# A change to a kernel

A Trainium2 kernel in raw Bass. Each change is traced through the code before it is run; then its result is given, and at the end why.

## The inputs

From the reference program:

~~~python
kernel_name = 'mk_xattn_ffn_d2_seqx_r4_2155e6'
~~~

The reference program's inputs, by name, type and shape:

~~~text
x: float32 [8, 256, 256]
ctx_1024: float32 [8, 256, 256]
mask_Bx1x1xS2_ff0: float32 [8, 1, 1, 256]
L0_xattn_cq_w: float32 [256, 256]
L0_xattn_cq_b: float32 [256]
L0_xattn_ck_w: float32 [256, 256]
L0_xattn_ck_b: float32 [256]
L0_xattn_cv_w: float32 [256, 256]
L0_xattn_cv_b: float32 [256]
L0_xattn_co_w: float32 [256, 256]
L0_xattn_co_b: float32 [256]
L0_xattn_co_g: float32 [256]
L0_xattn_co_be: float32 [256]
L0_xattn_sq_w: float32 [256, 256]
L0_xattn_sq_b: float32 [256]
L0_xattn_sk_w: float32 [256, 256]
L0_xattn_sk_b: float32 [256]
L0_xattn_sv_w: float32 [256, 256]
L0_xattn_sv_b: float32 [256]
L0_xattn_so_w: float32 [256, 256]
L0_xattn_so_b: float32 [256]
L0_xattn_so_g: float32 [256]
L0_xattn_so_be: float32 [256]
L0_xattn_fi_w: float32 [256, 1024]
L0_xattn_fi_b: float32 [1024]
L0_xattn_fo_w: float32 [1024, 256]
L0_xattn_fo_b: float32 [256]
L0_xattn_fo_g: float32 [256]
L0_xattn_fo_be: float32 [256]
L0_ffn_router_w: float32 [8, 256]
L0_ffn_router_b: float32 [8]
L0_ffn_experts_inter: float32 [7, 256, 1024]
L0_ffn_experts_out: float32 [7, 1024, 256]
L1_xattn_W_q: float32 [256, 256]
L1_xattn_b_q: float32 [256]
L1_xattn_W_k: float32 [256, 256]
L1_xattn_b_k: float32 [256]
L1_xattn_W_v: float32 [256, 256]
L1_xattn_b_v: float32 [256]
L1_xattn_W_o: float32 [256, 256]
L1_xattn_b_o: float32 [256]
L1_ffn_w_router: float32 [256]
L1_ffn_W1: float32 [256, 1024]
L1_ffn_b1: float32 [1024]
L1_ffn_W2: float32 [1024, 256]
L1_ffn_b2: float32 [256]
~~~

## The kernel

This version passes the check below. Parts that the changes do not touch are left out, as marked.

~~~python
from contextlib import ExitStack
import concourse.bass as bass
import numpy as np
from concourse import mybir
F32 = mybir.dt.float32
F32R = mybir.dt.float32r
U32 = mybir.dt.uint32
ACT = mybir.ActivationFunctionType
ALU = mybir.AluOpType
AX = mybir.AxisListType
P = 128
B, S, D, H = 8, 256, 256, 16
DH = D // H
NT = B * S // P
TB = S // P
KD = D // P
HG = H // 2
F = 1024
KF = F // P
NE = 7
CAP = B * S // 8
K_SELECT = S // 2
EPS = 1e-5
QSCALE = float(1.0 / np.sqrt(DH))
MASK_ROW = 3 * DH
MAX_ROW = MASK_ROW + 2
SROWS = MASK_ROW + 2
NA = 2 * B
NSET = 3
STEP, F_STEP, E_STEP, M_STEP = 8, 6, 7, 5
T_F0 = STEP * (NA + 1) + 6.5
T_E0 = T_F0 + F_STEP * (B - 1) + 23.5
T_C0 = T_E0 + E_STEP * NE + 21
T_M0 = T_C0 + STEP * (B - 1) + 18.5
(R_CV, R_CO, R_CG, R_CBE, R_SV, R_SO, R_SG, R_SBE, R_FO, R_FG, R_FBE) = range(11)
(R_LV, R_LO, R_B2, R_RT) = range(4)
SEMS = '''x_ld0 x_ld1 w_ld0 w_ld1 w_ld2 w_ld3 wraw_ld0 wraw_ld1 w_lo_s rowsF_ld rowsC_ld small_ld rowsA_ld mw_ld mask_in mask_out mask_zero zero_out
    ctx_ld ctx_hi_s x_ld2 mask_ld0 mask_ld1 mask_ld2 stk_k0 stk_k1 stk_k2 stk_q0 stk_q1 stk_q2 stk_m0 stk_m1 stk_m2
    ident_s zeros_s init_d init_p vext_s cols_s mask_s w0_hi w0_lo rw_done consts_s
    xn_var xn_ready h_ready ctx_ready hT_ps hT_hi_s hT_ready q_ps q_hi_s q_split k_ps k_hi_s k_split v_ps v_ready
    s_ps s_max mT_ps m_row st_ps exp_done pv_ps o_ev oT_ps o_norm aT_ps aT_hi_s aT_ready op_ps res_s ln_var resb_ready
    fT_ps fT_hi_s fT_ready fc1_ps gelu hid_hi hid_ready fc2_ps fres_s f_var f_sc f_nrm f_norm x_add f_var2 f_sc2 fh_ready
    lT_ps lT_hi_s lT_ready log_ps lg_done rt_e rt_exp rt_m cum_ps rt_idx scat
    ew_ld0 ew_ld1 ew_ld2 ew_ld3 xe_ld0 xe_ld1 xT_ps xT_s efc1_ps erelu efc2_ps y_ready st_y0 st_y1 kst_one
    gat_ld0 gat_ld1 gat_ld2 gat_ld3 comb_a comb_s xh_s score_s spread_s srow_ps onehot sel_ps selT_s ohT_ps ohT_s sig_t
    mfc1_ps mgelu mfc2_ps proc_s upd_ps x_out st_out dchain pchain'''.split()
class Chain:
    def __init__(self, eng, sem):
        self.eng, self.sem, self.n = eng, sem, 0
    def __call__(self, ins):
        self.n += 1
        ins.then_inc(self.sem, 1)
        self.eng.wait_ge(self.sem, self.n)
def side_by_side(*programs):
    waiting = [(next(p), n, p) for n, p in enumerate(programs)]
    while waiting:
        step, n, p = min(waiting, key=lambda w: w[:2])
        waiting.remove((step, n, p))
        try:
            waiting.append((next(p), n, p))
        except StopIteration:
            pass
def build(nc, x, ctxT, mask, wA, colA, rowA, fi, fo, fib, rw, rb, ein, eout, wC, colC, rowC, w1, w2, b1, out):
    moe_in = nc.dram_tensor("moe_in", [NE * CAP, D], F32, kind="Internal").ap()
    moe_out = nc.dram_tensor("moe_out", [NE * CAP + 1, D], F32, kind="Internal").ap()
    mask_dram = nc.dram_tensor("mask_dram", [B + 1, 2, HG, S], F32, kind="Internal").ap()
    x_t = x.rearrange("(t p) d -> p t d", p=P)
    out_t = out.rearrange("(t p) d -> p t d", p=P)
    scope = [ExitStack()]
    def sb(name, shape, dt=F32):
        return scope[-1].enter_context(nc.sbuf_tensor(name, shape, dt))
    def sem(name):
        return scope[0].enter_context(nc.semaphore(name))
    with scope[0] as root:
        ps = root.enter_context(nc.psum_tensor("ps", [P, 8 * 512], F32))
        S_PS, T_PS, PV_PS = ps[:, 0:1024], ps[:, 1024:2048], ps[:, 2048:2560]
        G = [ps[:, 2560 + 512 * i:3072 + 512 * i] for i in range(3)]
        xres = sb("xres", [P, NT, D])
        hres = sb("hres", [P, NT, D])
        lg = sb("lg", [P, NT, 8])
        ident = sb("ident", [P, P])
        half = sb("half", [P, 2])
        vext = [sb(f"vext{j}", [P, TB, H, 2 * DH]) for j in range(NSET)]
        probs = [sb(f"prob{r}", [P, 2, TB, S]) for r in range(4)]
        hT_hi, hT_lo = sb("hT_hi", [P, KD, S], F32R), sb("hT_lo", [P, KD, S], F32R)
        c_hi = [sb(f"c_hi{i}", [P, KD, S], F32R) for i in range(2)]
        c_lo = [sb(f"c_lo{i}", [P, KD, S], F32R) for i in range(2)]
        aT_hi, aT_lo = sb("aT_hi", [P, KD, S], F32R), sb("aT_lo", [P, KD, S], F32R)
        oext = sb("oext", [P, 4, S])
        attn = sb("attn", [P, TB, D])
        res = sb("res", [P, TB, D])
# ... lines 92 to 114 left out
        msum = sb("msum", [P, 8])
        wsel = sb("wsel", [P, NT, 2])
        slf = sb("slf", [P, NT, 2])
        slu = sb("slu", [P, NT, 2], U32)
        noop = sb("noop", [P, NT])
        red = sb("red", [P, NT])
        score = sb("score", [P, B, TB])
        sig = sb("sig", [P, B, TB])
        above = sb("above", [P, TB, 2])
        trank = sb("trank", [P, TB])
        def overlay(shapes):
            scope.append(ExitStack())
            tiles = [sb(*s) for s in shapes]
            scope.pop().close()
            return tiles
        KS = [P, HG, S]
# ... lines 131 to 148 left out
        W = [[(hi[:, i], lo[:, i]) for i in range(4)] for hi, lo in ((w0_hi, w0_lo), (w1_hi, w1_lo), (w0_hi, w0_lo))]
        fo_hi, fo_lo = (v[:].rearrange("p a k n -> p (a k n)").rearrange("p (k n) -> p k n", k=KF) for v in (w0_hi, w0_lo))
        sm = {k: sem(k) for k in SEMS}
        def mm3(pe, dst, lhs, rhs, first, last):
            pe.matmul(dst, lhs[0], rhs[0], start=first, stop=False)
            pe.matmul(dst, lhs[1], rhs[0], start=False, stop=False)
            return pe.matmul(dst, lhs[0], rhs[1], start=False, stop=last)
        def pe_project_T(pe, dst, w, src):
            for m in range(KD):
                for k in range(KD):
                    last = mm3(pe, dst[:, m * S:(m + 1) * S],
                               [v[:, k, m * P:(m + 1) * P] for v in w], [v[:, k, :] for v in src], k == 0, k == KD - 1)
            return last
        def pe_project(pe, dst, w, src):
            for t in range(TB):
                for k in range(KD):
                    last = mm3(pe, dst[:, t * D:(t + 1) * D],
                               [v[:, k, t * P:(t + 1) * P] for v in src], [v[:, k, :] for v in w], k == 0, k == KD - 1)
            return last
        def pe_transpose(pe, dst, src):
            for k in range(KD):
                for t in range(TB):
                    last = pe.transpose(dst[:, k * S + t * P:k * S + (t + 1) * P], src[:, t, k * P:(k + 1) * P], ident[:])
            return last
        def flat(v):
            return v.rearrange("p k s -> p (k s)")
        def hb(n):
            return hres[:, TB * (n % B):TB * (n % B) + TB, :]
        def xb(n):
            return xres[:, TB * (n % B):TB * (n % B) + TB, :]
        def used(n):
            return n // NSET + 1
        ITEMS = range(3 * B)
        CROSS, SELF, SECOND = 0, 1, 2
        def layer(n):
            return n // B
        def first_of(n):
            return 0 if n < NA else NA
        def end_of(n):
            return NA if n < NA else 3 * B
        def start_of(n):
            return STEP * n if n < NA else T_C0 + STEP * (n - NA)
        def k_bank(n):
            return G[0] if n else G[2]
        def score_pair(n, p):
            return T_PS if n == first_of(n) and p % 2 else S_PS
        PARTS = {"q": (q_parts[:, 0], q_parts[:, 0], q_parts[:, 1]), "k": (k_parts[:, 0], k_parts[:, 1], k_parts[:, 0])}
        def srows(n):
            return MASK_ROW if layer(n) == SECOND else SROWS
        def max_row(n):
            return MASK_ROW if layer(n) == SECOND else MAX_ROW
        def kv_start(n):
            return T_E0 + (n - NA + 5) * E_STEP if n in (NA, NA + 1) else start_of(n)
        def gbuf(f):
            return [probs[2 * (f % 2) + i][:].rearrange("p i t s -> p (i t s)") for i in range(2)]
        def hid(f):
            return qst[1 + f % 2], kst[1 + f % 2]
        def fT(f):
            return (hT_hi, hT_lo) if f % 2 == 0 else (c_hi[0], c_lo[0])
        LT = (c_hi[1], c_lo[1])
        def ffn_start(f):
            return T_F0 + F_STEP * f
        NCHUNK = 16
        T_CHUNK = [6 + 9 * i for i in range(8)] + [STEP * B + 30 + 9 * i for i in range(4)] + [T_E0 + 5 + 3 * i for i in range(4)]
        def chunk(i):
            if i < 4 or i >= 12:
                a, j = (1, i) if i < 4 else (2, i - 12)
                src = wA[4 + j] if i < 4 else wC[j]
                return src.rearrange("(k p) n -> p k n", p=P), flat(W[a][j][0]), flat(W[a][j][1]), QSCALE if j == 0 else 1.0
            if i < 8:
                k, half_n = (i - 4) // 2, slice(512 * (i % 2), 512 * (i % 2) + 512)
                return fi[k * P:(k + 1) * P, half_n], fi_hi[:, k, half_n], fi_lo[:, k, half_n], 1.0
            k = 2 * (i - 8)
            return fo[k * P:(k + 2) * P, :].rearrange("(k p) n -> p k n", p=P), flat(fo_hi[:, k:k + 2]), flat(fo_lo[:, k:k + 2]), 1.0
        GROUPS = [(0, 4), (4, 6), (6, 7), (7, 8)]
        def group_start(g):
            return ffn_start(GROUPS[g][1] - 1) + 15.5
        def tiles_of(g):
            return TB * GROUPS[g][0], TB * GROUPS[g][1]
        E_BUF = [0, 3, 1, 2, 0, 3, 0]
        E_USE = [E_BUF[:e].count(E_BUF[e]) for e in range(NE)]
        def expert_start(e):
            return T_E0 + E_STEP * e
        def e_weights(e):
            win, wout = ebuf[E_BUF[e]]
            return win[:].rearrange("p (k n) -> p k n", k=KD), wout[:].rearrange("p (k n) -> p k n", k=KF)
        XE = (attn, res)
        XT = [oext[:, 2 * i:2 * i + 2, :] for i in range(2)]
        YE = [flat(vext[0][:].rearrange("p t h e -> p t (h e)"))[:, 512 * i:512 * (i + 1)] for i in range(2)]
        def e_hidden(e):
            return [probs[2 * (e % 2) + i][:].rearrange("p i t s -> p (i t s)") for i in range(2)]
        def e_out(e):
            return PV_PS if e % 2 == 0 else G[2]
        def mod_start(i):
            return T_M0 + M_STEP * i
        RT = dict(wts=0, rank=128, rmask=256, tmp=384, valid=512, slotx=640, gt=768, eq=1280, pick=1792, part=1920)
        with nc.Block() as block:
            @block.sync
            def _(sp):
                def setup():
                    yield -100
                    sp.dma_start(xres[:, 0:TB, :], x_t[:, 0:TB, :]).then_inc(sm["x_ld0"], 16)
                    yield -98
                    for i in (1, 0):
                        sp.dma_start(w0_raw[i], wA[i].rearrange("(k p) n -> p k n", p=P)).then_inc(sm[f"w_ld{i}"], 16)
                    sp.dma_start(cols[:, 0:4, :], colA).then_inc(sm["cols_s"], 16)
                    sp.dma_start(cols[:, 4:6, :], colC).then_inc(sm["cols_s"], 16)
                    sp.dma_start(xres[:, TB:2 * TB, :], x_t[:, TB:2 * TB, :]).then_inc(sm["x_ld1"], 16)
                    sp.dma_start(w0_raw[2], wA[2].rearrange("(k p) n -> p k n", p=P)).then_inc(sm["w_ld2"], 16)
                    sp.dma_start(rows[:, 0:2, :], rowA[0:2].unsqueeze(0).to_broadcast([P, 2, D])).then_inc(sm["rowsA_ld"], 16)
                    sp.dma_start(w0_raw[3], wA[3].rearrange("(k p) n -> p k n", p=P)).then_inc(sm["w_ld3"], 16)
                    sp.dma_start(xres[:, 2 * TB:4 * TB, :], x_t[:, 2 * TB:4 * TB, :]).then_inc(sm["x_ld2"], 16)
                    yield 2
                    sp.dma_start(rows[:, 2:8, :], rowA[2:8].unsqueeze(0).to_broadcast([P, 6, D])).then_inc(sm["small_ld"], 16)
                    sp.dma_start(xres[:, 4 * TB:NT, :], x_t[:, 4 * TB:NT, :]).then_inc(sm["x_ld2"], 16)
                    sp.dma_start(fibc[:], fib).then_inc(sm["small_ld"], 16)
                    sp.dma_start(rbr[:], rb.to_broadcast([P, 8])).then_inc(sm["small_ld"], 16)
                    sp.dma_start(rw_raw[:], rw.rearrange("(k p) n -> p k n", p=P)).then_inc(sm["small_ld"], 16)
                    sp.dma_start(b1c[:], b1).then_inc(sm["small_ld"], 16)
                    yield 44
                    sp.wait_ge(sm["zeros_s"], 1)
                    for i in range(NE * CAP // P):
                        sp.dma_start(moe_in[i * P:(i + 1) * P, :], zeros[:]).then_inc(sm["zero_out"], 16)
                    sp.dma_start(moe_out[NE * CAP:NE * CAP + 1, :], zeros[0:1, :]).then_inc(sm["zero_out"], 16)
                    yield STEP * B + 32
                    sp.wait_ge(sm["h_ready"], B)
                    sp.dma_start(rows[:, R_CO:R_CBE + 1, :], rowA[R_FO:R_FBE + 1].unsqueeze(0).to_broadcast([P, 3, D])).then_inc(sm["rowsF_ld"], 16)
                    yield T_F0 + 8
                    sp.wait_ge(sm["h_ready"], NA)
                    sp.dma_start(rows[:, R_SV:R_SBE + 1, :], rowC.unsqueeze(0).to_broadcast([P, 4, D])).then_inc(sm["rowsC_ld"], 16)
                    yield T_E0 + 2
                    sp.wait_ge(sm["fc1_ps"], KF // 2 * B)
                    sp.dma_start(m1w[:], w1.rearrange("(k p) n -> p k n", p=P)).then_inc(sm["mw_ld"], 16)
                    sp.dma_start(m2w[:], w2.rearrange("(k p) n -> p k n", p=P)).then_inc(sm["mw_ld"], 16)
                def weights():
                    for i in range(NCHUNK):
                        yield T_CHUNK[i] - (8 if i < 12 else 3)
                        if i >= 2:
                            sp.wait_ge(sm["w_lo_s"], i - 1)
                        src = chunk(i)[0]
                        dst = wraw[i % 2][:] if 4 <= i < 8 else wraw[i % 2][:].rearrange("p (a n) -> p a n", a=KD)
                        sp.dma_start(dst, src).then_inc(sm[f"wraw_ld{i % 2}"], 16)
                def context(n):
                    yield kv_start(n) - 20 if n else -99
                    done = n if n < B else n - B
                    if done:
                        sp.wait_ge(sm["ctx_ready"], done)
                    sp.dma_start(ctx_raw[:], ctxT[n % B].rearrange("(k p) s -> p k s", p=P)).then_inc(sm["ctx_ld"], 16)
                def stack(n, which):
                    j = n % NSET
                    dst = qst[j] if which == "q" else kst[j]
                    for s in range(2):
                        for c in range(3):
                            sp.dma_start(dst[64 * s + DH * c:64 * s + DH * (c + 1), :, :].bitcast(F32), PARTS[which][c][:, s, :].bitcast(F32)).then_inc(sm[f"stk_{which}{j}"], 16)
                def stack_k(n):
                    j = n % NSET
                    yield kv_start(n) - 5 if n else -9
                    if n >= NA + NSET or NSET <= n < NA:
                        sp.wait_ge(sm["st_ps"], HG * (n - NSET + 1))
                    elif n >= NA:
                        sp.wait_ge(sm["kst_one"], n - NA + 1)
                    elif n:
                        sp.wait_ge(sm["init_p"], 2 * n)
                    else:
                        sp.wait_ge(sm["init_d"], 2)
                    sp.wait_ge(sm["k_split"], n + 1)
                    stack(n, "k")
                    if n < B + NSET:
# ... lines 317 to 323 left out
                def stack_q(n):
# ... lines 325 to 327 left out
                    if n >= NA + NSET or NSET <= n < NA:
                        sp.wait_ge(sm["st_ps"], HG * (n - NSET + 1))
                    elif n >= NA:
                        sp.wait_ge(sm["kst_one"], n - NA + 1)
                    elif n:
                        sp.wait_ge(sm["init_p"], 2 * n)
                    else:
# ... lines 335 to 341 left out
                def expert_weights(e):
                    yield (T_F0 + 2, T_F0 + 10, ffn_start(6) + 6, ffn_start(7) + 6, *(expert_start(k) + 7.5 for k in (0, 1, 4)))[e]
                    if e == 0:
                        sp.wait_ge(sm["st_ps"], HG * NA)
                    elif e == 1:
                        sp.wait_ge(sm["op_ps"], NA)
                    elif e < 4:
                        sp.wait_ge(sm["fc2_ps"], e + 5)
                    else:
# ... lines 351 to 354 left out
                def expert_tokens(e):
                    yield expert_start(e) - (4 if e < 2 else 8)
                    if e == 0:
                        sp.wait_ge(sm["scat"], 16 * 2 * NT)
                        sp.wait_ge(sm["x_add"], B)
                    if e >= 2:
                        sp.wait_ge(sm["xT_ps"], e - 1)
                    sp.dma_start(XE[e % 2][:], moe_in[e * CAP:(e + 1) * CAP, :].rearrange("(t p) d -> p t d", p=P)).then_inc(sm[f"xe_ld{e % 2}"], 16)
                def expert_store(e):
                    yield expert_start(e) + 7.8
                    sp.wait_ge(sm["y_ready"], e + 1)
                    sp.dma_start(moe_out[e * CAP:(e + 1) * CAP, :].rearrange("(t p) d -> p t d", p=P), YE[e % 2].rearrange("p (t d) -> p t d", t=TB)).then_inc(sm[f"st_y{e % 2}"], 16)
                def store(i):
                    yield mod_start(i) + 7
                    sp.wait_ge(sm["x_out"], i + 1)
                    sp.dma_start(out_t[:, TB * i:TB * (i + 1), :], xb(i)).then_inc(sm["st_out"], 16)
# ... lines 371 to 377 left out
            def _(pe):
                def source(n):
                    return (hT_hi, hT_lo) if layer(n) == SELF else (c_hi[n % 2], c_lo[n % 2])
                def queries(n):
# ... lines 382 to 385 left out
                    if n == NA:
                        pe.wait_ge(sm["k_split"], n + 2)
                    elif n in (1, NA + 1):
                        pe.wait_ge(sm["q_split"], n)
                    elif n:
                        pe.wait_ge(sm["k_split"], n)
                    if layer(n) == SELF:
# ... lines 393 to 398 left out
                    if n == 0:
                        pe.wait_ge(sm["w0_lo"], 2)
                    elif n == B:
                        pe.wait_ge(sm["w_lo_s"], 4)
                    pe_project_T(pe, G[0], W[layer(n)][0], (hT_hi, hT_lo)).then_inc(sm["q_ps"], 1)
                def keys_values(n):
                    t0, r = kv_start(n), n - first_of(n)
                    yield t0 - 7 if n else -15
                    if r >= 2:
                        pe.wait_ge(sm["m_row"], n - 1)
                    elif n == NA + 1:
                        pe.wait_ge(sm["k_split"], n)
                    elif n and n != NA:
                        pe.wait_ge(sm["q_split"], n + 1)
                    if layer(n) != SELF:
                        pe.wait_ge(sm["ctx_ready"], n + 1 if n < B else n - B + 1)
                    if n == 0:
                        pe.wait_ge(sm["w0_lo"], 1)
                    elif n == NA:
                        pe.wait_ge(sm["w_lo_s"], NCHUNK)
                    pe_project_T(pe, k_bank(n), W[layer(n)][1], source(n)).then_inc(sm["k_ps"], 1)
                    yield t0 - 4.7
                    if n == 0:
                        pe.wait_ge(sm["w0_lo"], 3)
                    elif n == NA:
                        pe.wait_ge(sm["xT_s"], 5)
                    elif n == NA + 1:
                        pe.wait_ge(sm["xT_s"], NE - 1)
                        pe.wait_ge(sm["v_ready"], n)
                    elif r <= 3:
                        pe.wait_ge(sm["v_ready"], n)
                    pe_project(pe, G[1], W[layer(n)][2], source(n)).then_inc(sm["v_ps"], 1)
                def attention(n):
                    j, t0, last_item = n % NSET, start_of(n), end_of(n)
                    for p in range(HG):
# ... lines 434 to 439 left out
                        if n == NA and p == 0:
                            pe.wait_ge(sm["erelu"], 2 * NE)
                        elif n != first_of(n) or p == HG:
                            pe.wait_ge(sm["s_max"], HG * n + p)
                        elif p >= 2:
                            pe.wait_ge(sm["s_max"], HG * n + p - 1)
                        for t in range(TB):
# ... lines 447 to 511 left out
                def ffn(f):
# ... lines 513 to 516 left out
                    if f == 0:
                        pe.wait_ge(sm["m_row"], NA - 1)
                    elif f == 1:
                        pe.wait_ge(sm["m_row"], NA)
                    pe_transpose(pe, G[0], hb(f)).then_inc(sm["fT_ps"], 1)
                    for i, pair in enumerate((S_PS, T_PS)):
                        yield t0 - 3 + 1.5 * i
                        if i == 0:
                            pe.wait_ge(sm["fT_ready"], f + 1)
                        if f:
                            pe.wait_ge(sm["gelu"], KF * (f - 1) + 4 * (i + 1))
                        elif i == 0:
                            pe.wait_ge(sm["w_lo_s"], 8)
                            pe.wait_ge(sm["s_max"], HG * NA)
# ... lines 531 to 584 left out
                def expert(e):
# ... lines 586 to 589 left out
                    if e == 0:
                        pe.wait_ge(sm["lT_ready"], B)
                    elif e >= 5:
                        pe.wait_ge(sm["v_ready"], NA + e - 4)
                    else:
                        pe.wait_ge(sm["xT_s"], e)
                    pe_transpose(pe, G[1], XE[e % 2]).then_inc(sm["xT_ps"], 1)
                    for i, pair in enumerate((S_PS, T_PS)):
                        yield t0 + 1.7 * i
                        if i == 0:
# ... lines 600 to 610 left out
                    for t in range(TB):
                        for k in range(KF):
                            yield t0 + 3.4 + 1.7 * t
                            if t == 0 and k % 4 == 0:
                                pe.wait_ge(sm["erelu"], 2 * e + k // 4 + 1)
                                if k == 0 and e == 0:
                                    pe.wait_ge(sm["fres_s"], B)
                                elif k == 0 and e == 1:
                                    pe.wait_ge(sm["rt_idx"], len(GROUPS))
                                elif k == 0:
                                    pe.wait_ge(sm["y_ready"], e - 1)
                            last = pe.matmul(dst[:, t * D:(t + 1) * D], hidden[k // 4][:, (k % 4) * S + t * P:(k % 4) * S + (t + 1) * P],
# ... lines 623 to 635 left out
                    yield t0 - 3
                    pe.wait_ge(sm["onehot"], i + 1)
                    if i:
                        pe.wait_ge(sm["selT_s"], i)
                    else:
                        pe.wait_ge(sm["s_max"], HG * 3 * B)
                    for k in range(KD):
                        for t in range(TB):
                            last = pe.matmul(S_PS[:, k * P:(k + 1) * P], hb(i)[:, t, k * P:(k + 1) * P], oh[:, t, :], start=(t == 0), stop=(t == TB - 1))
                    last.then_inc(sm["sel_ps"], 1)
                    if i:
                        pe.wait_ge(sm["ohT_s"], i)
                    for t in range(TB):
                        last = pe.transpose(S_PS[:, 512 + t * P:512 + (t + 1) * P], oh[:, t, :], ident[:])
                    last.then_inc(sm["ohT_ps"], 1)
                    yield t0
                    pe.wait_ge(sm["selT_s"], i + 1)
                    if i == 0:
                        pe.wait_ge(sm["mw_ld"], 32)
                        pe.wait_ge(sm["exp_done"], HG * 3 * B)
                    for m in range(KF):
                        if i and m % 4 == 0:
                            pe.wait_ge(sm["mgelu"], KF * (i - 1) + m + 4)
                        for k in range(KD):
                            last = pe.matmul(T_PS[:, m * P:(m + 1) * P], m1w[:, k, m * P:(m + 1) * P], selT[:, k, :], start=(k == 0), stop=(k == KD - 1))
                        if m % 4 == 3:
                            last.then_inc(sm["mfc1_ps"], 1)
                    yield t0 + 2.5
                    if i:
                        pe.wait_ge(sm["x_out"], i)
                    else:
                        pe.wait_ge(sm["o_ev"], 4 * 3 * B)
                    for k in range(KF):
                        pe.wait_ge(sm["mgelu"], KF * i + k + 1)
                        last = pe.matmul(PV_PS[:, 0:D], mg[:, i % 2, k, :], m2w[:, k, :], start=(k == 0), stop=(k == KF - 1))
                    last.then_inc(sm["mfc2_ps"], 1)
                    yield t0 + 5.2
                    pe.wait_ge(sm["proc_s"], i + 1)
                    pe.wait_ge(sm["ohT_s"], i + 1)
                    for t in range(TB):
                        last = pe.matmul(PV_PS[:, t * D:(t + 1) * D], ohT[:, t, :], proc[:], start=True, stop=True)
                    last.then_inc(sm["upd_ps"], 1)
                side_by_side(*(queries(n) for n in ITEMS), *(keys_values(n) for n in ITEMS), *(attention(n) for n in ITEMS),
                             *(ffn(f) for f in range(B)), *(route(g) for g in range(len(GROUPS))), *(expert(e) for e in range(NE)),
                             *(mod(i) for i in range(B)))
            @block.scalar
            def _(act):
                def setup():
                    yield -100
                    act.dma_start(mrow, mask).then_inc(sm["mask_in"], 16)
                    yield -96
                    act.wait_ge(sm["ctx_ld"], 16)
                    act.activation(c_hi[0][:], ctx_raw[:], ACT.Copy).then_inc(sm["ctx_hi_s"], 1)
                    for i, at in ((1, -95), (0, -94), (2, -60), (3, -30)):
                        yield at
                        act.wait_ge(sm[f"w_ld{i}"], 16)
                        act.activation(w0_hi[:, i], w0_raw[i], ACT.Copy, scale=QSCALE if i == 0 else 1.0).then_inc(sm["w0_hi"], 1)
                def mask_rows():
                    yield -93
                    act.wait_ge(sm["mask_s"], 1)
                    for c in range(2):
                        act.dma_start(mask_dram[0:B, c], mhl[:, c, :].bitcast(F32).unsqueeze(1).to_broadcast([B, HG, S])).then_inc(sm["mask_out"], 16)
                    yield -20
                    act.wait_ge(sm["zeros_s"], 1)
                    act.dma_start(mask_dram[B], zeros[0:2, :].unsqueeze(1).to_broadcast([2, HG, S])).then_inc(sm["mask_zero"], 16)
                def high(n, which, at):
                    part, col, bank = (q_parts, 2 * layer(n), G[0]) if which == "q" else (k_parts, 2 * layer(n) + 1, k_bank(n))
                    yield at
                    if n == 0 and which == "k":
                        act.wait_ge(sm["cols_s"], 35)
                    if n == NA and which == "k":
                        act.wait_ge(sm["rt_idx"], len(GROUPS))
                    act.wait_ge(sm[f"{which}_ps"], n + 1)
                    if n:
                        act.wait_ge(sm[f"stk_{which}{(n - 1) % NSET}"], 96 * used(n - 1))
                    for m in range(KD):
                        last = act.activation(part[:, 0, m, :], bank[:, m * S:(m + 1) * S], ACT.Identity, bias=cols[:, col, m:m + 1])
                    last.then_inc(sm[f"{which}_hi_s"], 1)
                def queries(n):
                    t0 = start_of(n)
                    yield t0 - 11.6
                    act.wait_ge(sm["hT_ps"], n + 1)
                    act.activation(flat(hT_hi[:]), G[0], ACT.Copy).then_inc(sm["hT_hi_s"], 1)
                    yield from high(n, "q", t0 - 9.4)
                def attention(n):
                    t0 = start_of(n)
                    for p in range(HG):
                        yield t0 + 11.6 + p
                        act.wait_ge(sm["st_ps"], HG * n + p + 1)
                        if n == NA and p < 4:
                            act.wait_ge(sm["efc2_ps"], NE)
                        if HG * n + p >= 4:
                            act.wait_ge(sm["pv_ps"], (HG * n + p - 4) // 2 + 1)
                        act.activation(probs[p % 4][:].rearrange("p i t s -> p (i t s)"), T_PS, ACT.Exp).then_inc(sm["exp_done"], 1)
                        if p in (3, 5, 7):
                            yield from evacuate(n, (p - 3) // 2)
                    yield from evacuate(n, 3)
                    yield t0 + 24
                    act.wait_ge(sm["aT_ps"], n + 1)
                    act.activation(flat(aT_hi[:]), G[1], ACT.Copy).then_inc(sm["aT_hi_s"], 1)
                def evacuate(n, u):
                    yield start_of(n) + (14.65, 16.65, 18.65, 20.2)[u]
                    act.wait_ge(sm["pv_ps"], 4 * n + u + 1)
                    if u == 0 and n:
                        act.wait_ge(sm["oT_ps"], 2 * n)
                    act.activation(oext[:, u, :], PV_PS[:, S * (u % 2):S * (u % 2 + 1)], ACT.Copy).then_inc(sm["o_ev"], 1)
                def apply(dst, src, i):
                    for t in range(TB):
                        last = act.activation(dst[:, t, :], src[:, t, :], ACT.Identity, bias=nmr[i][:, t:t + 1], scale=rstd[i][:, t:t + 1])
                    return last
# ... lines 746 to 775 left out
                def route(g):
                    yield group_start(g) + 0.5
                    a, b = tiles_of(g)
                    act.wait_ge(sm["rt_e"], g + 1)
                    act.activation(rt[:, RT["wts"] + 8 * a:RT["wts"] + 8 * b], rt[:, RT["tmp"] + 8 * a:RT["tmp"] + 8 * b], ACT.Exp).then_inc(sm["rt_exp"], 1)
                def expert(e):
# ... lines 782 to 786 left out
                    act.activation(flat(XT[e % 2]), G[1], ACT.Copy).then_inc(sm["xT_s"], 1)
                    for i, pair in enumerate((S_PS, T_PS)):
                        yield t0 + 1.8 + 1.7 * i
                        act.wait_ge(sm["efc1_ps"], 2 * e + i + 1)
                        if e >= 2:
                            act.wait_ge(sm["efc2_ps"], e - 1)
                        elif e:
                            act.wait_ge(sm["hid_ready"], 2 * B)
                        act.activation(hidden[i], pair, ACT.Relu).then_inc(sm["erelu"], 1)
# ... lines 796 to 820 left out
            def _(gp):
# ... lines 822 to 870 left out
                def router_weights():
                    yield 20
                    gp.wait_ge(sm["small_ld"], 80)
                    ch(gp.tensor_copy(rw_hi[:], rw_raw[:]))
                    gp.tensor_tensor(rw_lo[:], rw_raw[:], rw_hi[:].bitcast(F32), ALU.subtract).then_inc(sm["rw_done"], 1)
                def context(n):
                    yield kv_start(n) - 15
                    i, count = n % 2, n if n < B else n - B
                    gp.wait_ge(sm["ctx_ld"], 16 * (count + 1))
                    if n == NA:
                        gp.wait_ge(sm["fc1_ps"], KF // 2 * B)
                    elif n == NA + 1:
                        gp.wait_ge(sm["log_ps"], B)
                    elif n >= 2:
                        gp.wait_ge(sm["v_ps"], n - 1)
                    ch(gp.tensor_copy(c_hi[i][:], ctx_raw[:]))
                    gp.tensor_tensor(c_lo[i][:], ctx_raw[:], c_hi[i][:].bitcast(F32), ALU.subtract).then_inc(sm["ctx_ready"], 1)
                def power(i):
                    ch(gp.tensor_tensor(rstd[i][:], var[i][:], half[:], ALU.pow))
                def normed(dst, src, i):
                    for t in range(TB):
                        last = gp.tensor_scalar(dst[:, t, :], src[:, t, :], mv[i][:, t, 0:1], rstd[i][:, t:t + 1], ALU.subtract, ALU.mult)
                    return last
                def spread_bias(i):
                    for t in range(TB):
                        last = gp.tensor_scalar(nmr[i][:, t:t + 1], mv[i][:, t, 0:1], -1.0, rstd[i][:, t:t + 1], ALU.mult, ALU.mult)
                    return last
                def affine(dst, src, g, be):
                    ch(gp.tensor_tensor(src, src, rows[:, g, :].unsqueeze(1).to_broadcast([P, TB, D]), ALU.mult))
                    return gp.tensor_tensor(dst, src, rows[:, be, :].unsqueeze(1).to_broadcast([P, TB, D]), ALU.add)
                def add_row(dst, row):
                    return gp.tensor_tensor(dst, dst, rows[:, row, :].unsqueeze(1).to_broadcast([P, TB, D]), ALU.add)
                def attention(n):
# ... lines 904 to 916 left out
                    else:
                        if n == 0:
                            gp.wait_ge(sm["rowsA_ld"], 16)
                        elif n == B:
                            gp.wait_ge(sm["small_ld"], 80)
                        gp.wait_ge(sm["hT_ps"], n + 1)
# ... lines 923 to 953 left out
                def scatter(g):
                    a, b = tiles_of(g)
                    for t in range(a, b):
                        yield group_start(g) + 4 + 0.6 * (t - a)
                        if t == a:
                            gp.wait_ge(sm["rt_idx"], g + 1)
                            gp.wait_ge(sm["fh_ready"], GROUPS[g][1])
                            gp.wait_ge(sm["zero_out"], 16 * (NE * CAP // P + 1))
                        for r in range(2):
                            gp.indirect_dma_start(moe_in, bass.IndirectOffsetOnAxis(ap=slu[:, t, r:r + 1], axis=0), hres[:, t, :], None,
                                                  bounds_check=NE * CAP - 1, oob_is_err=False).then_inc(sm["scat"], 16)
                def gather(b):
                    yield T_E0 + E_STEP * NE + 2 + 0.5 * b if b < 2 else start_of(NA + b - 2) - 16.9
                    if b == 0:
                        gp.wait_ge(sm["st_y0"], 16 * 4)
                        gp.wait_ge(sm["st_y1"], 16 * 3)
                    if b >= 4:
                        gp.wait_ge(sm["comb_s"], b - 3)
                    for t in range(TB):
                        for r in range(2):
                            gp.indirect_dma_start(gat[:, b % 4, t, r, :], None, moe_out, bass.IndirectOffsetOnAxis(ap=slu[:, TB * b + t, r:r + 1], axis=0),
                                                  bounds_check=NE * CAP, oob_is_err=False).then_inc(sm[f"gat_ld{b % 4}"], 16)
                def mod(i):
                    yield mod_start(i) - 7
                    gp.wait_ge(sm["score_s"], i + 1)
                    if i:
                        gp.wait_ge(sm["srow_ps"], i)
                    else:
                        gp.wait_ge(sm["comb_s"], B)
                    gp.tensor_copy(spread[:], score[:, i].unsqueeze(2).to_broadcast([P, TB, P])).then_inc(sm["spread_s"], 1)
                side_by_side(setup(), weights(), router_weights(), *(context(n) for n in ITEMS if n and layer(n) != SELF), *(attention(n) for n in ITEMS),
                             *(ffn(f) for f in range(B)), *(scatter(g) for g in range(len(GROUPS))), *(gather(b) for b in range(B)),
                             *(mod(i) for i in range(B)))
            @block.vector
            def _(dve):
                ch = Chain(dve, sm["dchain"])
                def setup():
                    yield -100
                    dve.memset(kst[0][:].bitcast(F32), 1.0).then_inc(sm["init_d"], 1)
                    yield -96
                    dve.wait_ge(sm["ctx_hi_s"], 1)
                    dve.tensor_tensor(c_lo[0][:], ctx_raw[:], c_hi[0][:].bitcast(F32), ALU.subtract).then_inc(sm["ctx_ready"], 1)
                    yield -93
                    dve.wait_ge(sm["cols_s"], 32)
                    for i in (0, 2, 4):
                        dve.tensor_scalar(cols[:, i, :], cols[:, i, :], QSCALE, None, ALU.mult).then_inc(sm["cols_s"], 1)
                def mask_rows():
                    yield -94.5
                    dve.wait_ge(sm["mask_in"], 16)
                    ch(dve.tensor_scalar(mrow, mrow, -3.0e38, None, ALU.max))
                    ch(dve.tensor_copy(mhl[:, 0, :], mrow))
                    dve.tensor_tensor(mhl[:, 1, :], mrow, mhl[:, 0, :].bitcast(F32), ALU.subtract).then_inc(sm["mask_s"], 1)
                def first_weights():
                    for count, (i, at) in enumerate(((1, -95), (0, -94), (2, -60), (3, -30))):
                        yield at
                        dve.wait_ge(sm["w0_hi"], count + 1)
                        dve.scalar_tensor_tensor(w0_lo[:, i], w0_raw[i], QSCALE if i == 0 else 1.0, w0_hi[:, i].bitcast(F32),
                                                 ALU.mult, ALU.subtract).then_inc(sm["w0_lo"], 1)
                def second_stacks():
                    for e, j in ((2, 1), (3, 2), (6, 0)):
                        yield expert_start(e) + 8
                        dve.wait_ge(sm["efc2_ps"], e + 1)
                        dve.memset(kst[j][:].bitcast(F32), 1.0).then_inc(sm["kst_one"], 1)
                    yield T_C0 + 9
                    dve.wait_ge(sm["st_y0"], 16 * 4)
                    dve.wait_ge(sm["st_y1"], 16 * 3)
                    ch(dve.memset(vext[0][:], 1.0))
                def stats(src, i):
                    for t in range(TB):
                        last = dve.bn_stats(bn[i][:, t, :], src[:, t, :])
                    ch(last)
                    for t in range(TB):
                        last = dve.bn_aggr(mv[i][:, t, :], bn[i][:, t, :])
                    ch(last)
                    return dve.tensor_scalar(var[i][:], mv[i][:, :, 1], EPS, None, ALU.add)
                def low(dst_hi, dst_lo, bank):
                    return dve.tensor_tensor(flat(dst_lo[:]), bank, flat(dst_hi[:]).bitcast(F32), ALU.subtract)
                def split(n, which, at):
                    part, col, bank = (q_parts, 2 * layer(n), G[0]) if which == "q" else (k_parts, 2 * layer(n) + 1, k_bank(n))
                    yield at
                    if n == 0 and which == "k":
                        dve.wait_ge(sm["cols_s"], 35)
                    dve.wait_ge(sm[f"{which}_hi_s"], n + 1)
                    for m in range(KD):
                        last = dve.scalar_tensor_tensor(part[:, 1, m, :], bank[:, m * S:(m + 1) * S], cols[:, col, m:m + 1],
                                                        part[:, 0, m, :].bitcast(F32), ALU.add, ALU.subtract)
                    last.then_inc(sm[f"{which}_split"], 1)
                def queries(n):
                    t0 = start_of(n)
                    if layer(n) != SELF:
                        yield (-97, -25)[n] if n < 2 else t0 - 18
                        if n < 2:
                            dve.wait_ge(sm[f"x_ld{n}"], 16)
                        elif n in (2, 4):
                            dve.wait_ge(sm["x_ld2"], 8 * n)
                        if n:
                            dve.wait_ge(sm["xn_ready"], n if n < B else n - B)
                        if layer(n) == SECOND:
                            dve.wait_ge(sm["comb_s"], n - NA + 1)
                        stats(xb(n), 0).then_inc(sm["xn_var"], 1)
                    yield t0 - 11.2
                    dve.wait_ge(sm["hT_hi_s"], n + 1)
                    low(hT_hi, hT_lo, G[0]).then_inc(sm["hT_ready"], 1)
                    yield from split(n, "q", t0 - 8.8)
                def values(n):
                    yield kv_start(n) - 4
                    j = n % NSET
                    dve.wait_ge(sm["v_ps"], n + 1)
                    if n == 0:
                        dve.wait_ge(sm["rowsA_ld"], 16)
                    if n == B:
                        dve.wait_ge(sm["small_ld"], 80)
                    if n == NA:
                        dve.wait_ge(sm["rowsC_ld"], 16)
                    if n >= NSET:
                        dve.wait_ge(sm["pv_ps"], 4 * (n - NSET + 1))
                    else:
                        dve.wait_ge(sm["vext_s"], n + 1)
                    for t in range(TB):
                        last = dve.tensor_tensor(vext[j][:, t, :, 0:DH], G[1][:, t * D:(t + 1) * D].rearrange("p (h d) -> p h d", d=DH),
                                                 rows[:, R_SV if layer(n) else R_CV, :].rearrange("p (h d) -> p h d", d=DH), ALU.add)
                    last.then_inc(sm["v_ready"], 1)
                def attention(n):
                    j, t0 = n % NSET, start_of(n)
                    for p in range(HG):
                        yield t0 + 0.5 + p
                        dve.wait_ge(sm["s_ps"], HG * n + p + 1)
                        dve.tensor_reduce(nmax[n % 2][:, :, :, p].rearrange("p t s -> p s t"), score_pair(n, p).rearrange("p (s t k) -> p s t k", s=2, t=TB),
                                          AX.X, ALU.max, negate=True).then_inc(sm["s_max"], 1)
                    yield t0 + 8.9
                    dve.wait_ge(sm["mT_ps"], n + 1)
                    if n:
                        dve.wait_ge(sm[f"stk_m{(n - 1) % NSET}"], 32 * used(n - 1))
                    dve.tensor_copy(m_hi[:], G[0][0:H, 0:S]).then_inc(sm["m_row"], 1)
                    yield t0 + 22
                    for t in range(TB):
                        dve.wait_ge(sm["oT_ps"], 2 * n + t + 1)
                        grp = G[1 + t].rearrange("p (g s e) -> p g s e", s=2, e=2 * DH)
                        ch(dve.reciprocal(rsum[:, t, :].rearrange("p (g s) -> p g s", s=2), grp[:, :, :, DH]))
                        last = dve.tensor_tensor(attn[:, t, :].rearrange("p (s g d) -> p g s d", s=2, g=HG), grp[:, :, :, 0:DH],
                                                 rsum[:, t, :].rearrange("p (g s) -> p g s", s=2).unsqueeze(3).to_broadcast([P, HG, 2, DH]), ALU.mult)
                    last.then_inc(sm["o_norm"], 1)
                    yield t0 + 24.4
                    dve.wait_ge(sm["aT_hi_s"], n + 1)
                    low(aT_hi, aT_lo, G[1]).then_inc(sm["aT_ready"], 1)
                    yield t0 + 27.6
                    dve.wait_ge(sm["op_ps"], n + 1)
                    dve.wait_ge(sm["resb_ready"], n + 1 if n < NA else n + B + 1)
# ... lines 1102 to 1152 left out
                def route(g):
# ... lines 1154 to 1156 left out
                    def field(name):
                        return rt[:, RT[name] + 8 * a:RT[name] + 8 * b].rearrange("p (t e) -> p t e", e=8)
                    def square(name):
                        return rt[:, RT[name]:RT[name] + 64 * nt].rearrange("p (t e f) -> p t e f", e=8, f=8)
                    def by_rank(name):
                        return rt[:, RT[name]:RT[name] + 16 * nt].rearrange("p (t r e) -> p t r e", r=2, e=8)
# ... lines 1163 to 1165 left out
                    if g == 0:
                        dve.wait_ge(sm["stk_q0"], 96 * used(NA - 1))
                        dve.wait_ge(sm["stk_k0"], 96 * used(NA - 1))
                        dve.wait_ge(sm["consts_s"], 6)
                        ch(dve.memset(rt[:, RT["valid"]:RT["valid"] + 128], 0.0))
# ... lines 1171 to 1203 left out
                def expert(e):
                    yield expert_start(e) + 7.2
                    dve.wait_ge(sm["efc2_ps"], e + 1)
                    if e >= 2:
                        dve.wait_ge(sm[f"st_y{e % 2}"], 16 * (e // 2))
                    dve.tensor_copy(YE[e % 2], e_out(e)).then_inc(sm["y_ready"], 1)
                def keep(b):
                    yield T_E0 + 2 + 5 * b
                    if b == 0:
                        dve.wait_ge(sm["fh_ready"], B)
                    for t in range(TB * b, TB * b + TB):
                        last = dve.scalar_tensor_tensor(xres[:, t, :], hres[:, t, :], noop[:, t:t + 1], xres[:, t, :], ALU.mult, ALU.add)
                    ch(last)
                def combine(b):
                    yield start_of(NA + b) - 20.4
                    dve.wait_ge(sm[f"gat_ld{b % 4}"], 64 * (b // 4 + 1))
                    for r in range(2):
                        if r:
                            yield start_of(NA + b) - 19.4
                            dve.wait_ge(sm["comb_a"], b + 1)
                        for t in range(TB):
                            tile = TB * b + t
                            last = dve.scalar_tensor_tensor(xres[:, tile, :], gat[:, b % 4, t, r, :], wsel[:, tile, r:r + 1], xres[:, tile, :], ALU.mult, ALU.add)
                        last.then_inc(sm["comb_a" if r == 0 else "comb_s"], 1)
                def mod(i):
# ... lines 1229 to 1257 left out
def kernel(**inputs):
# ... lines 1259 to 1263 left out
    def head_cols(w):
        return w.reshape(-1, 2, HG, DH).transpose(0, 1, 3, 2).reshape(w.shape)
    def head_col_bias(v):
        return v.reshape(2, HG, DH).transpose(2, 1, 0).reshape(P, 2)
    def col(v):
        return v.reshape(-1, P).T
# ... lines 1270 to 1288 left out
    for name, v in data.items():
        v = _np.ascontiguousarray(v)
        arrays[f"in_{name}"] = v
        args.append(nc.dram_tensor(f"in_{name}", v.shape, _mybir.dt.from_np(v.dtype), kind="ExternalInput").ap())
    args.append(nc.dram_tensor("out_0", (B * S, D), F32, kind="ExternalOutput").ap())
# ... lines 1294 to 1297 left out
~~~

## The check

Each version is built for the chip and then run in the instruction-level simulator with its race detector on. The run must end, and the outputs must be finite and agree with the reference within bounds. A version can fail by a data race, a semaphore race, a deadlock, NaN or inf, wrong values, a read of memory that it has not written, or a refusal by the build. The simulator fills memory that was never written with NaN and refuses most reads of bytes that still belong to an earlier tile.

## Change 1, to the kernel above

~~~diff
--- before.py
+++ after.py
@@ -258,9 +258,10 @@
                     sp.dma_start(rows[:, 0:2, :], rowA[0:2].unsqueeze(0).to_broadcast([P, 2, D])).then_inc(sm["rowsA_ld"], 16)
                     sp.dma_start(w0_raw[3], wA[3].rearrange("(k p) n -> p k n", p=P)).then_inc(sm["w_ld3"], 16)
                     sp.dma_start(xres[:, 2 * TB:4 * TB, :], x_t[:, 2 * TB:4 * TB, :]).then_inc(sm["x_ld2"], 16)
-                    yield 2
+                    yield -6.4
+                    sp.dma_start(xres[:, 4 * TB:NT, :], x_t[:, 4 * TB:NT, :]).then_inc(sm["x_ld2"], 16)
+                    yield 10.5
                     sp.dma_start(rows[:, 2:8, :], rowA[2:8].unsqueeze(0).to_broadcast([P, 6, D])).then_inc(sm["small_ld"], 16)
-                    sp.dma_start(xres[:, 4 * TB:NT, :], x_t[:, 4 * TB:NT, :]).then_inc(sm["x_ld2"], 16)
                     sp.dma_start(fibc[:], fib).then_inc(sm["small_ld"], 16)
                     sp.dma_start(rbr[:], rb.to_broadcast([P, 8])).then_inc(sm["small_ld"], 16)
                     sp.dma_start(rw_raw[:], rw.rearrange("(k p) n -> p k n", p=P)).then_inc(sm["small_ld"], 16)
@@ -686,7 +687,7 @@
                     yield -96
                     act.wait_ge(sm["ctx_ld"], 16)
                     act.activation(c_hi[0][:], ctx_raw[:], ACT.Copy).then_inc(sm["ctx_hi_s"], 1)
-                    for i, at in ((1, -95), (0, -94), (2, -60), (3, -30)):
+                    for i, at in ((1, -95), (0, -94), (2, -11), (3, -3)):
                         yield at
                         act.wait_ge(sm[f"w_ld{i}"], 16)
                         act.activation(w0_hi[:, i], w0_raw[i], ACT.Copy, scale=QSCALE if i == 0 else 1.0).then_inc(sm["w0_hi"], 1)
@@ -1004,7 +1005,7 @@
                     ch(dve.tensor_copy(mhl[:, 0, :], mrow))
                     dve.tensor_tensor(mhl[:, 1, :], mrow, mhl[:, 0, :].bitcast(F32), ALU.subtract).then_inc(sm["mask_s"], 1)
                 def first_weights():
-                    for count, (i, at) in enumerate(((1, -95), (0, -94), (2, -60), (3, -30))):
+                    for count, (i, at) in enumerate(((1, -95), (0, -94), (2, -10.9), (3, -3))):
                         yield at
                         dve.wait_ge(sm["w0_hi"], count + 1)
                         dve.scalar_tensor_tensor(w0_lo[:, i], w0_raw[i], QSCALE if i == 0 else 1.0, w0_hi[:, i].bitcast(F32),
~~~

### Trace

1. The hunks, in order.
   - SP `setup`: the load of `xres[:, 4 * TB:NT, :]` (`x_ld2` +16) moves from step 2 to -6.4. The `small_ld` loads (`rows[:, 2:8]`, `fibc`, `rbr`, `rw_raw`, `b1c`) move from 2 to 10.5.
   - ACT `setup`: `w0_hi` for i=2 moves from -60 to -11, and for i=3 from -30 to -3.
   - DVE `first_weights`: `w0_lo` for i=2 moves to -10.9, and for i=3 to -3.
   - No shape, operand, bank or semaphore name changes.

2. Space and operand rules: every moved instruction keeps its text, engine and operands. Nothing new is allocated, so no sum is needed.

3. Third weight: can the new ACT and DVE places form a cycle? ACT at -11 waits `w_ld2` >= 16, a load that SP issued at -98. It follows `hT_hi_s` (-11.6) and precedes the q part (-9.4). DVE at -10.9 waits `w0_hi` >= 3, since count is 2, and its `low(hT_hi, ...)` at -11.2 stands before it. ACT's third increment needs nothing from DVE at -10.9. PE reads W[0][2] at -4.7 after `w0_lo` >= 3, and that count is reached only by the DVE instruction for i=2. Closed.

4. Fourth weight: ACT reaches it at -3, after `hT_hi` of item 1 (-3.6), which waits `hT_ps` >= 2. PE must pass values(0), which needs `w0_lo` >= 3, already given at -10.9. The printed PE gates up to there do not need the fourth weight. DVE at -3 waits `w0_hi` >= 4, with ACT's instruction not behind it. The PE wait before the output projection is in the part left out of `attention`. No cycle shows.

5. Does anything overwrite `w0_raw[3]` before the later reads? The placement of `w0_raw` is in the lines left out around the overlays, so an overlap with `wraw`, written from step -2, cannot be decided. No finding rests on it.

6. `small_ld`: the total stays 5 x 16 = 80. Printed waits ask for 80 (`router_weights` at 20, `values(B)`, gpsimd at n == B), so no wait can be met by a subset. On SP, 10.5 precedes the step 44 block. `rows[:, 2:8]` holds rows from R_CG on, while `rowsA_ld` covers R_CV and R_CO. The layer 0 gate on R_CG is in a part left out of `attention`. Nothing printed breaks here.

7. `x_ld2`: which increments can meet each wait? SP issues load A, `xres[:, 2 * TB:4 * TB]`, at -98, and load B, `xres[:, 4 * TB:NT]`, now at -6.4. DVE `queries(n)` has `elif n in (2, 4): dve.wait_ge(sm["x_ld2"], 8 * n)`. The values are 16 for n=2 and 32 for n=4. The first wait stands at 16 - 18 = -2, the second at 32 - 18 = 14. The second asks for the full sum and is sound. The first must mean load A alone, so load B must not be issued until that wait has passed.

8. Is SP held back at -6.4 by anything later than DVE's step -2? Printed SP waits before -6.4 are `context(1)` at -12 (`ctx_ready` >= 1) and `stack_k(0)` at -9 (`init_d` >= 2, `k_split` >= 1). The `q_split` of item 0 is produced on DVE at -8.8. All of these come from DVE work ahead of -2. Nothing else in the printed lines waits on `x_ld2` or on load A having landed.

9. How did step 2 differ? DVE runs `split(1, "q")` at 8 - 8.8 = -0.8, after the wait at -2. An SP wait on the second `q_split`, in `stack_q(1)`, would put load B behind DVE's wait if it stands before step 2. Its yield and that wait are left out, so this is only a consistent explanation. At -6.4 even `q_split` 2 cannot have been required: it follows several DVE steps later.

10. Does queue order close it? Both loads are issued by SP, with 128 partitions spread over 16 engines. The Trainium skill page "DMA: Bandwidth & Descriptors" states that each engine posts its own +1, that completion is not FIFO per issuing engine, and that two in-flight DMAs sharing a semaphore can fill the count with the later one's increments. Engine 0 may post for A and B while engine 15 has posted nothing. Then `x_ld2` reaches 16 with part of `xres[:, 2 * TB:4 * TB]` not landed, and `stats(xb(2), 0)` reads it. The long time since -98 is no ordering. The question stays open.

11. Weighing: the weight moves close by `w0_hi` and `w0_lo`, and the small loads by the total of 80 where printed. The moved x load leaves DVE's wait for 16 exposed to increments of two unordered DMAs. This mixing is independent of which values happen to arrive, so a race detector should report it at that semaphore first. The data race on `xres` is its consequence. The forecast is a semaphore race on `x_ld2`.

Verdict before the run: it fails with a semaphore race (chance of passing: 14 in 100).

### Result

The version failed with a semaphore race.

~~~text
SemaphoreRace: SP (I-84) increments semaphore 120:x_ld2 from 16 to 32 and is not ordered after DVE (I-9869)'s wait for it >= 16, which can be met by SP (I-62) (incremented it to 16) and also by this update: on hardware the wait may pass after either.
~~~

## Trying a fix

Steps 7 and 10 found it: DVE (I-9869) waits for x_ld2 >= 16, counting load A, SP (I-62), while load B, SP (I-84), raises it to 32. Ordering B after A's increment suffices. Waiting on SP for A avoids needing DVE progress at -6.4.

~~~diff
--- before.py
+++ after.py
@@ -260,4 +260,5 @@
                     sp.dma_start(xres[:, 2 * TB:4 * TB, :], x_t[:, 2 * TB:4 * TB, :]).then_inc(sm["x_ld2"], 16)
                     yield -6.4
+                    sp.wait_ge(sm["x_ld2"], 16)
                     sp.dma_start(xres[:, 4 * TB:NT, :], x_t[:, 4 * TB:NT, :]).then_inc(sm["x_ld2"], 16)
                     yield 10.5
~~~

At SP's new wait only load A has been issued, so 16 means A landed, and B's increment follows the one DVE counts. A needs no compute engine, so the wait cannot close a cycle, and the total stays 32. The remaining risk is hidden: the later w0_raw[3] reads may meet a write to overlaid storage, and a left-out gate may depend on the moved small_ld loads. Passing is still more likely. Chance of passing: 77 in 100.

The patched version passed the check.

The run confirms that ordering the second load after the first one's increment is enough, and that the remaining moves pass together; it proves no hunk alone, and the patched version was not run on a chip. The patch cures the fault. It gives up any overlap of these two loads, and SP's later instructions stand behind the wait as well. The two hidden risks in the forecast, guesses at left-out lines, did not show.

## Why change 1 failed

An increment that a wait for at least a count does not count is safe when it is ordered after that wait, or after the increments that the wait did count. The message shows the first missing; the patch supplies the second.

Before the change, the likely protection was the one that step 9 describes; the `stack_q` lines are left out.

A chip is exposed too (not run): `stats(xb(2), 0)` could read stale `xres`. The early issue of the first load makes this unlikely, but no printed wait excludes it.

The trace in hindsight. The forecast was right, and by the real cause. Step 10 and the counts in step 7 decided it.

Step 7's last sentence, "load B must not be issued until that wait has passed", is too strict: load B may also be issued before that wait, once load A's increment to 16 is complete, and the patch that passed does this.

Step 8's "All of these come from DVE work ahead of -2" claims more than the print gives: printed DVE code raises `init_d` once, to 1, and SP waits for 2; the other increment and the place of the first `k_split` are left out. Step 9 rested on the unprinted `stack_q`, and its "cannot have been required" was a guess from step numbers. The message settles that no SP wait before the second load orders it after DVE's wait.

Steps 4, 5 and 6 left the fourth weight, `w0_raw` and the `rows` gate partly open. The patched version keeps those moves, so the check finds no fault there.

To carry over. When a load is issued earlier and shares a semaphore with another load, check that its issue is ordered after each wait for a partial count, or after the increments which that wait counts; being issued long after the other load, or on the same queue, does not give that order.
